# A change to a kernel

A Trainium2 kernel in raw Bass. Each change is traced through the code before it is run; then its result is given, and at the end why.

## The inputs

From the reference program:

~~~python
kernel_name = 'mk_dlrm_tower_d1_rec_r8_325c94'
~~~

The reference program's inputs, by name, type and shape:

~~~text
dense_ctx: float32 [2048, 16]
ids: int32 [2048, 40]
tbl_0: float32 [12500, 64]
tbl_1: float32 [1250, 64]
tbl_2: float32 [1250, 64]
tbl_3: float32 [125000, 64]
tbl_4: float32 [1250, 64]
tbl_5: float32 [12500, 64]
tbl_6: float32 [125000, 64]
tbl_7: float32 [1000, 64]
tbl_8: float32 [1000, 64]
tbl_9: float32 [125000, 64]
tbl_10: float32 [12500, 64]
tbl_11: float32 [1250, 64]
tbl_12: float32 [12500, 64]
tbl_13: float32 [1250, 64]
tbl_14: float32 [1000, 64]
tbl_15: float32 [1250, 64]
tbl_16: float32 [1250, 64]
tbl_17: float32 [1250, 64]
tbl_18: float32 [1250, 64]
tbl_19: float32 [1250, 64]
tbl_20: float32 [1000, 64]
tbl_21: float32 [1000, 64]
tbl_22: float32 [1250, 64]
tbl_23: float32 [1000, 64]
tbl_24: float32 [1250, 64]
tbl_25: float32 [12500, 64]
tbl_26: float32 [12500, 64]
tbl_27: float32 [1250, 64]
tbl_28: float32 [1250, 64]
tbl_29: float32 [12500, 64]
tbl_30: float32 [1250, 64]
tbl_31: float32 [1000, 64]
tbl_32: float32 [1000, 64]
tbl_33: float32 [1000, 64]
tbl_34: float32 [1000, 64]
tbl_35: float32 [1250, 64]
tbl_36: float32 [1250, 64]
tbl_37: float32 [1000, 64]
tbl_38: float32 [1000, 64]
tbl_39: float32 [1250, 64]
W_top1: float32 [796, 512]
b_top1: float32 [512]
W_top2: float32 [512, 256]
b_top2: float32 [256]
W_top3: float32 [256, 1]
L0_rec_W: float32 [780, 64, 64]
~~~

## The kernel

This version passes the check below. Parts that the changes do not touch are left out, as marked.

~~~python
import concourse.bass as bass
import concourse.mybir as mybir
import numpy as np
from contextlib import ExitStack
B, F, D, DENSE = 2048, 40, 64, 16
N1, N2 = 512, 256
P128 = 128
SIZES = (512, 512, 512, 512)
GROUPS = len(SIZES)
GB = max(SIZES)
FIRST_ROW = [sum(SIZES[:_g]) for _g in range(GROUPS)]
TILES = [_s // P128 for _s in SIZES]
PAIRS = F // 2
JP = 4
J0 = PAIRS - JP
B_ROWS = 16
B_PAIRS = 2 * B_ROWS * 2 * JP
# ... lines 18 to 30 stand in the diff
RAMP_TO, A_LAST = 10, 8
def ramp_units(a_items, b_items):
    here = {k: max(HOT_US, 14.0 + 10.4 * (J0 - k)) for k in range(PAIRS)}
    out, a, i, now, act = [], 0, 0, HOT_US, HOT_US
    while a_items[a][1] >= RAMP_TO:
        a_here, b_here = here[a_items[a][1]], here[b_items[i][1]]
        if b_here <= now and act <= now + DVE_US:
            out.append((b_items[i], True))
            i, act, now = i + 1, max(act, now + DVE_US) + ACT_US, now + DVE_US
        elif a_here <= now:
            out.append((a_items[a], False))
            a, now = a + 1, now + A_US
        elif b_here <= now:
            out.append((b_items[i], False))
            i, now = i + 1, now + 2 * DVE_US
        else:
            now = min(a_here, b_here)
    a0, i0 = a, i
    apart = (len(a_items) - A_LAST - a0) / (len(b_items) - i0)
    while a < len(a_items) or i < len(b_items):
        if i < len(b_items) and a >= a0 + apart * (i - i0) and b_items[i][1] >= a_items[a][1]:
            out.append((b_items[i], i % 6 != 5))
            i += 1
        else:
            out.append((a_items[a], False))
# ... lines 56 to 63 stand in the diff
    for a, item in enumerate(a_items):
        out.append(item)
        while i < len(b_items) and a >= 2 + 1.74 * i:
            out.append(b_items[i])
            i += 1
    return out
GROUP_UNITS = [group_units(_g) for _g in range(GROUPS)]
# ... lines 71 to 81 stand in the diff
PART = 32
PART_ENDS = (QUADS - PART, QUADS)
# ... lines 84 to 90 stand in the diff
    return part, q - (PART_ENDS[part - 1] if part else 0)
def z_place(block, half):
    part, at = z_part(block // 4)
    return 32 * (block % 4) + at, 2 * part + half
# ... lines 95 to 116 left out
def on_act(i):
    if i < len(RAMP_SUMS):
        return RAMP_SUMS[i]
    return UNITS[B_AT[i]][1][1] == B_ROWS or i % 6 != 5
def on_pool(i):
    return i >= len(RAMP_SUMS) and not on_act(i)
def act_sums(i):
    return sum(on_act(x) for x in range(i))
def pool_sums(i):
    return sum(on_pool(x) for x in range(i))
# ... lines 127 to 133 stand in the diff
HALF = GB // 2
MLP_STEPS = N1 // P128 + N2 // P128 + 1
W_COLS, WB_COLS = 2 * D, 2 * JP * D
CHUNK, W_SLOTS = 10 * W_COLS, 3
def w_layout(g):
# ... lines 139 to 145 stand in the diff
            at += CHUNK - at % CHUNK
        place[item] = at
        at += cols
    return place, -(-at // CHUNK)
# ... lines 150 to 152 left out
W_SETS = [0, W_LOADS[0], W_LOADS[0] + W_LOADS[1]]
def w_of(n):
    g, unit = UNITS[n]
    at = W_PLACES[min(g, 1)][0][unit[:2] if unit[0] == "b" else unit]
# ... lines 157 to 162 stand in the diff
def cut_at(c, cut):
    if c < W_SLOTS:
        return 0
    first = W_LAST[c - W_SLOTS] + 1
    return min(first + W_APART * cut, W_FIRST[c] - 8) if cut else first
# ... lines 168 to 188 stand in the diff
    at = red_at((g + 1) * QUADS - 1)
    return at + 0.01 * (m + 1) if g == GROUPS - 1 else int(at) + 8.6 + MLP_APART * m
def pair_needed(step):
    return step[1] * PAIRS + PAIRS - 1 - UNITS[step[2]][1][1]
def mix_at(n):
    g, (_, k) = UNITS[n]
# ... lines 195 to 226 stand in the diff
            need = pair_needed(step)
            while pair <= need:
                while pair not in landed:
                    marks.append(None)
                    due = max(due, now) + GATHER_US + REST_US
                    pool = max(pool + GATHER_US, due)
                    if len(marks) == sum(gathers(m) for m in range(RUN_END, issued + 1)):
                        landed[issued] = pool + LAND_US
                        issued += 1
# ... lines 236 to 249 stand in the diff
            pool = max(pool, now) + SUM_US
        room = int(step_us(steps[at + 1]) / 1.9) if at + 1 < len(steps) else 0
        room = max(room, 1 + int((now - due) / SPACE_US[0]) if count["main"] < RAMP_UNITS else 0)
# ... lines 253 to 259 stand in the diff
                pool, due = max(pool + GATHER_US + PAUSE_US, now), due + SPACE_US[0]
            else:
                pool = max(pool + GATHER_US, now + 1.9 * extra)
                if extra + 1 >= room:
                    due = max(now + 1.9 * extra - 1.0, due) + SPACE_US[issued // PAIRS]
# ... lines 265 to 269 left out
PE_STEPS, GATHER_MARKS, POOL_SUMS = schedule()
TR_UNIT, _units = [], 0
for _s in PE_STEPS:
    if _s[0] == "main":
# ... lines 274 to 280 stand in the diff
    steps += [(TR_UNIT[min(r + 1, JP - 1)] + 0.30005 + 0.00001 * r, ("vn", 0, r)) for r in range(JP)]
    steps += [(red_at(g * QUADS + end - 1) + 0.00001, ("z", g, p)) for g in range(GROUPS)
# ... lines 283 to 288 stand in the diff
ACT_STEPS = act_order()
Z_STEPS = [s for s in ACT_STEPS if s[0] in ("z", "zb")]
Z_COUNT = {s: n + 1 for n, s in enumerate(Z_STEPS)}
def z_tiles(step):
# ... lines 293 to 299 stand in the diff
    AX = mybir.AxisListType
    ctx = ExitStack()
    with ctx:
        def sb(name, shape, dt=fp32):
# ... lines 304 to 310 stand in the diff
        PB = sb("PB", [P128, PB_SLOTS, 2, WB_COLS])
        zB = sb("zB", [P128, GB // P128, B_PAIRS + REST_COLS])
        z = sb("z", [P128, ZT, GB])
        w1s = sb("w1s", [P128, ZT, N1])
        w2s = sb("w2s", [P128, N1 // P128, N2])
        w3s = sb("w3s", [P128, N2 // P128])
        b1s = sb("b1s", [P128, N1 // P128])
# ... lines 318 to 323 stand in the diff
        ranks = sb("ranks", [P128, HOT_TILES])
        rest = sb("rest", [P128, 512])
        Ups = ctx.enter_context(nc.psum_tensor("Ups", [P128, U_SLOTS, 2, 512], fp32))
        Zps = ctx.enter_context(nc.psum_tensor("Zps", [P128, 2, 512], fp32))
        idx_loaded = sem("idx_loaded")
        idx_rest = sem("idx_rest")
        rested = sem("rested")
        consts_loaded = sem("consts_loaded")
        ranks_made = sem("ranks_made")
        ids_loaded = [sem(f"ids_loaded{n}") for n in range(2)]
        ids_zeroed = sem("ids_zeroed")
        ids_spread = sem("ids_spread")
        hot_loaded = [sem(f"hot_loaded{n}") for n in range(JP)]
        hot_made = sem("hot_made")
        hot_read = sem("hot_read")
        back_done = sem("back_done")
        vn_done = sem("vn_done")
        ident_zeroed = sem("ident_zeroed")
        ident_ready = sem("ident_ready")
        sel_zeroed = sem("sel_zeroed")
        sel_ready = sem("sel_ready")
        gathered = [sem(f"gathered{n}") for n in range(STAGE_SLOTS)]
        natural = [sem(f"natural{n}") for n in range(JP)]
        wf_loaded = [sem(f"wf_loaded{n}") for n in range(W_SLOTS)]
        dense_loaded = sem("dense_loaded")
        tr_done = sem("tr_done")
        main_done = sem("main_done")
        red_done = sem("red_done")
        ztr_done = sem("ztr_done")
        mlp_done = sem("mlp_done")
        mul_done = sem("mul_done")
        sums_act = sem("sums_act")
        sums_dve = sem("sums_dve")
# ... lines 357 to 362 stand in the diff
        z_done = sem("z_done")
        mlp_out = sem("mlp_out")
        y_written = sem("y_written")
        block = ctx.enter_context(nc.Block())
        def wait(eng, s, value):
            if value > 0:
                eng.wait_ge(s, value)
        def natural_rows(m, t):
            g, r = divmod(m, PAIRS)
# ... lines 372 to 386 stand in the diff
            j = 2 * (JP - 1 - r) + f
            table = tables[ORDER[2 * J0 + j]].rearrange("(p k) e -> p (k e)", k=HOT_TILES)
            for rows in (slice(0, HOT_CUT), slice(HOT_CUT, HOT_ROWS)):
                eng.dma_start(V[rows, HOT_TABLES + j, :], table[rows, :]).then_inc(hot_loaded[r], 16)
        @block.sync
        def _(sp):
            sp.dma_start(idx[:, :TILES[0], :], ids[:, :TILES[0], :]).then_inc(idx_loaded, 16)
            for r in range(JP):
                j = 2 * (JP - 1 - r)
                if r < 2:
                    ends = (j, j + 2) if r == 0 else (0, j + 2)
                    sp.wait_ge(ids_zeroed, r + 1)
# ... lines 399 to 404 stand in the diff
                g, (_, k) = UNITS[n]
                a, rows = A_INDEX[n], SIZES[g]
                wait_v(sp, g * PAIRS + PAIRS - 1 - k)
                wait(sp, red_done, quads_before(a))
                lo, hi = slice(0, D), slice(D, 2 * D)
                for to, b, source, at in ((hi, 0, hi, k), (lo, 0, lo, k + 1), (lo, 1, hi, k + 2), (hi, 1, lo, k + 3)):
                    sp.dma_start(P[to, a % P_SLOTS, b, :rows], V[source, v_slot(g, at), :rows]
                                 ).then_inc(mixed[D_AT.index(n) % 2], 16)
            for c, (group, load) in enumerate(CHUNKS):
                while mixes < len(D_AT) and mix_at(D_AT[mixes]) < cut_at(c, 0):
# ... lines 415 to 422 stand in the diff
                        (w3s[:, :], w3),
                        (b1s[:, :], b1),
                        (b2s[:, :], b2),
                    ):
                        sp.dma_start(dst, src).then_inc(consts_loaded, 16)
                for g in range(GROUPS):
                    if c == w_of(J_LAST[g])[0] + 4:
                        t0, at = FIRST_ROW[g] // P128, B_PAIRS + REST_PAIRS
                        wait(sp, ztr_done, 2 * g)
                        sp.wait_ge(rest_zeroed, 1)
                        sp.dma_start(zB[:, :TILES[g], at:at + DENSE], dense[:, t0:t0 + TILES[g], :]
                                     ).then_inc(dense_loaded, 16)
                x = W_SETS[min(group, 1)] + load
                for cut in range(W_CUTS):
                    at = cut * CHUNK // W_CUTS
                    while mixes < len(D_AT) and mix_at(D_AT[mixes]) < cut_at(c, cut):
# ... lines 439 to 445 stand in the diff
            for n in D_AT[mixes:]:
                mix(n)
            sp.wait_ge(y_written, 16 * GROUPS)
        @block.gpsimd
        def _(pool):
# ... lines 451 to 458 left out
            marks, rests, issued, summed = iter(GATHER_MARKS), 0, 0, 0
            def row_sums(i):
# ... lines 461 to 463 left out
                pool.wait_ge(mul_done, n + 1)
                wait(pool, ztr_done, 2 * g)
# ... lines 466 to 473 left out
                pool.tensor_tensor(zB[:, t, at:at + 4 * JP], p[:, :, 0], p[:, :, 1], ALU.add).then_inc(sums_pool, 1)
            for m in range(JP, GROUPS * PAIRS):
                g, r = divmod(m, PAIRS)
                if m == PAIRS:
# ... lines 478 to 485 stand in the diff
                            summed += 1
                        issued += m >= RUN_END
# ... lines 488 to 504 stand in the diff
        def _(act):
            for r in range(JP):
                hot_table(act, r, 0)
            for step in ACT_STEPS:
                kind, g, x = step
                if kind == "sum":
# ... lines 511 to 514 left out
                    if x == 0:
                        act.wait_ge(mul_done, n + 1)
                        wait(act, ztr_done, 2 * group)
                    p = PB[:, g % PB_SLOTS, b, D * j:D * j + D]
                    last = act.activation(p, p, ACT.Copy, accum_out=zB[:, t, at:at + 1])
                    if x == 2 * j_fields(k) - 1:
                        last.then_inc(sums_act, 1)
                    continue
                rows = SIZES[g]
                if kind == "v":
                    slot = U_AT[("tr", g, x)] % U_SLOTS
                    act.wait_ge(tr_done, x + 1)
                    act.copy(V[:, v_slot(g, PAIRS - 1 - x), :rows], Ups[:, slot, 0, :rows]).then_inc(v_done, 1)
                elif kind == "vn":
                    slot = U_AT[("back", 0, x)] % U_SLOTS
                    at = P128 * (JP - 1 - x)
# ... lines 531 to 537 stand in the diff
                    if g and 2 * x == H2:
                        act.wait_ge(y_written, 16 * g)
                    act.copy(z[:, 2 * x:2 * x + 2, :rows], Zps[:, :, :rows]).then_inc(z_done, 1)
                elif kind == "zb":
                    slot = U_AT[("ztr", g, x)] % U_SLOTS
# ... lines 543 to 545 left out
                    if x:
                        act.copy(z[:, ZT - 1, :HALF], Ups[:, slot, 0, :HALF]).then_inc(z_done, 1)
                    else:
                        act.copy(z[:, ZB_TILE:ZB_TILE + 2, :rows], Ups[:, slot, :, :rows]).then_inc(z_done, 1)
                else:
                    slot = U_AT[("mlp", g, x)] % U_SLOTS
# ... lines 552 to 561 left out
                    else:
                        act.copy(z[:, H2, :P128], out[:, :P128]).then_inc(mlp_out, 1)
                        act.wait_ge(mlp_out, (g + 1) * MLP_STEPS)
                        act.dma_start(y[FIRST_ROW[g]:FIRST_ROW[g] + rows, :].rearrange("(t n) o -> t (n o)", n=P128),
# ... lines 566 to 573 stand in the diff
            dve.wait_ge(sel_zeroed, 1)
            dve.memset(sel[:, 31:32], 1.0).then_inc(sel_ready, 1)
            dve.wait_ge(ranks_made, 1)
            for r in range(JP):
# ... lines 578 to 584 left out
                for x in range(HOT_TILES):
                    n = HOT_TILES * r + x
                    before, last = divmod(n - HOT_SLOTS, HOT_TILES)
                    if n >= HOT_SLOTS and last == HOT_TILES - 1:
                        dve.wait_ge(tr_done, before + 1)
                    elif n >= HOT_SLOTS:
                        dve.wait_ge(hot_read, (HOT_TILES - 1) * before + last + 1)
                    dve.tensor_scalar(hot(n), V[:HOT_ROWS, j:j + 2, :].bitcast(i32), ranks[:HOT_ROWS, x:x + 1], None,
                                      ALU.is_equal).then_inc(hot_made, 1)
            def row_sums(n):
# ... lines 595 to 597 left out
                dve.wait_ge(mul_done, n + 1)
                wait(dve, ztr_done, 2 * g)
# ... lines 600 to 602 left out
                                  ).then_inc(sums_dve, 1)
            owed, copied = None, PAIRS
            for n in range(TOTAL):
                while copied < GROUPS * PAIRS and TR_UNIT[copied] < n:
# ... lines 607 to 623 stand in the diff
                    elif i >= 0 and on_pool(i):
                        dve.wait_ge(sums_pool, pool_sums(i + 1))
                    elif i >= 0:
                        dve.wait_ge(sums_dve, dve_sums(i + 1))
                    if B_INDEX[n] == 0:
# ... lines 629 to 635 stand in the diff
                    if unit[0] == "d":
                        v = p
                        mix, turn = D_AT.index(n) % 2, D_AT.index(n) // 2
                        dve.wait_ge(mixed[mix], 16 * 4 * (turn + 1))
                    else:
                        jp = v_slot(g, unit[2])
                        v = V[:, jp:jp + 1, :rows].to_broadcast([P128, 2, rows])
                        wait(dve, red_done, quads_before(A_INDEX[n]))
                    dve.tensor_tensor(p, Ups[:, slot, :, :rows], v, ALU.mult).then_inc(mul_done, 1)
# ... lines 645 to 651 stand in the diff
            pe.wait_ge(ident_ready, 1)
            pe.wait_ge(sel_ready, 1)
            def wait_slot(step):
                at = U_AT[step] - U_SLOTS
                if at < 0:
                    return
                kind, g, x = U_USES[at]
                if kind == "main":
                    pe.wait_ge(mul_done, x + 1)
                elif kind == "tr":
# ... lines 662 to 667 stand in the diff
                    pe.wait_ge(mlp_out, g * MLP_STEPS + x + 1)
# ... lines 669 to 674 stand in the diff
                if kind == "tr" and (g, x) < (0, JP):
                    j = HOT_TABLES + 2 * (JP - 1 - x)
                    pe.wait_ge(hot_loaded[x], 16 * 4)
                    for c in range(HOT_TILES):
                        n = HOT_TILES * x + c
                        pe.wait_ge(hot_made, n + 1)
                        for f in range(2):
                            last = pe.matmul(Ups[D * f:D * f + D, slot, 0, :], V[:HOT_ROWS, j + f, D * c:D * c + D],
                                             hot(n)[:, f, :], start=c == 0, stop=c == HOT_TILES - 1)
# ... lines 684 to 689 stand in the diff
                        last = pe.transpose(Ups[:, slot, 0, P128 * t:P128 * (t + 1)],
                                            V[:, v_slot(0, PAIRS - 1 - x), P128 * t:P128 * (t + 1)], ident[:, :])
# ... lines 692 to 698 stand in the diff
                elif kind == "main":
                    unit = UNITS[x][1]
                    k = unit[1]
                    c, at = w_of(x)
                    pe.wait_ge(wf_loaded[c % W_SLOTS], 16 * W_CUTS * (c // W_SLOTS + 1))
                    wait_v(pe, g * PAIRS + PAIRS - 1 - k)
                    for strip in range(4):
                        out = slice(32 * strip, 32 * strip + 32)
                        for b in range(2):
                            rows = slice(D * b, D * b + D)
                            if unit[0] == "b":
                                r0 = P128 * unit[2] + 32 * strip
                                cols = D * j_fields(k)
                                last = pe.matmul(Ups[out, slot, b, :cols], V[rows, v_slot(g, k), r0:r0 + 32],
                                                 wf[rows, c % W_SLOTS, at:at + cols], start=True, stop=True)
                            else:
                                bank, pair = b, k
                                if unit[0] == "d":
                                    bank = int(b == strip // 2)
                                    pair = k + 2 * bank + b
                                last = pe.matmul(Ups[out, slot, bank, :size],
                                                 wf[rows, c % W_SLOTS, at + 32 * strip:at + 32 * strip + 32],
                                                 V[rows, v_slot(g, pair), :size], start=True, stop=True)
                    last.then_inc(main_done, 1)
                elif kind == "red":
                    part, at = z_part(x)
                    units = quad_units(g * QUADS + x)
                    pe.wait_ge(mul_done, units[-1] + 1)
                    if at == 0:
                        copied = ("z", g, part - 1) if part else ("z", g - 1, len(PART_ENDS) - 1)
                        wait(pe, z_done, Z_COUNT.get(copied, 0))
# ... lines 730 to 737 left out
                    last.then_inc(red_done, 1)
                elif kind == "ztr":
                    end = B0[g] + TILES[g] if x else B0[g + 1]
                    pe.wait_ge(sums_act, act_sums(end))
                    wait(pe, sums_dve, dve_sums(end))
                    wait(pe, sums_pool, pool_sums(end))
# ... lines 744 to 753 left out
                    last.then_inc(ztr_done, 1)
                elif x < 4:
# ... lines 756 to 767 left out
                    for b in range(2):
                        rows = slice(D * b, D * b + D)
                        last = pe.matmul(Ups[:, slot, b, :HALF], w1s[rows, ZT - 1, cols], z[rows, ZT - 1, :HALF],
                                         start=False, stop=True)
                    last.then_inc(mlp_done, 1)
                elif x < 6:
                    for k in range(4):
                        if x == 4:
                            pe.wait_ge(mlp_out, g * MLP_STEPS + k + 1)
                        last = pe.matmul(Ups[:, slot, 0, :size], w2s[:, k, P128 * (x - 4):P128 * (x - 3)],
                                         h1[:, k, :size], start=k == 0, stop=k == 3)
                    last.then_inc(mlp_done, 1)
                else:
                    for k in range(2):
                        pe.wait_ge(mlp_out, g * MLP_STEPS + 5 + k)
                        for t in range(TILES[g]):
                            last = pe.matmul(Ups[32 * t:32 * t + 1, slot, 0, :P128], w3s[:, k:k + 1],
                                             z[:, H2 + k, P128 * t:P128 * (t + 1)], start=k == 0, stop=k == 1)
                    last.then_inc(mlp_done, 1)
def kernel(**inputs):
    import concourse.bacc as bacc
    from concourse.bass_utils import run_bass_kernel_spmd
    W = np.asarray(inputs["L0_rec_W"])
    W1 = np.asarray(inputs["W_top1"])
    first = {}
    for i in range(F):
        first[i] = sum(F - 1 - a for a in range(i)) - i - 1
# ... lines 795 to 800 stand in the diff
        for item, at in places.items():
            at += W_SETS[g] * CHUNK
            if item[0] == "b":
                for b in range(2):
                    for j in range(j_fields(item[1])):
                        n, swapped = pair(2 * item[1] + b, F - j_fields(item[1]) + j)
                        wu[b, :, at + D * j:at + D * j + D] = W[n].T if swapped else W[n]
            else:
                for _, half, i, j, turned, rows in unit_pairs(item):
                    n, swapped = pair(i, j)
                    wu[rows, :, at + D * half:at + D * half + D] = W[n].T if turned != swapped else W[n]
    for n, item in enumerate(A_ITEMS):
        for block, half, i, j, _, _ in unit_pairs(item):
# ... lines 814 to 823 left out
    arrays = {
# ... lines 825 to 829 left out
        "w1": w1,
        "b1": np.ascontiguousarray(np.asarray(inputs["b_top1"]).reshape(-1, P128).T),
        "w2": np.ascontiguousarray(inputs["W_top2"]),
# ... lines 833 to 845 stand in the diff
~~~

## The check

Each version is built for the chip and then run in the instruction-level simulator with its race detector on. The run must end, and the outputs must be finite and agree with the reference within bounds. A version can fail by a data race, a semaphore race, a deadlock, NaN or inf, wrong values, a read of memory that it has not written, or a refusal by the build. The simulator fills memory that was never written with NaN and refuses most reads of bytes that still belong to an earlier tile. The race detector takes semaphore waits and drains, with what follows from them, as order. Queue order serves between TensorE's matmuls and transposes, except in the row-tile case below; on another engine it does not order a compute instruction's write after an earlier compute instruction's read, whatever the distance. It also counts as data races, when nothing orders them, two engines on one PSUM bank and 32-partition quadrant, reads included; two matmuls from different row tiles of one tiling mode into one bank and quadrant; and two Pool instructions in which different Q7 cores both read or both write the same 16 partitions, the cores being counted from each operand's start partition. A wait on an engine's compute instruction covers its earlier compute instructions. Most reads of SBUF or PSUM bytes last written under another tensor's name are refused, padding included.

## Change 1, to the kernel above

~~~diff
--- before.py
+++ after.py
@@ -18,13 +18,19 @@
 B_KEYS = B_ROWS + 1
 REST_PAIRS, REST_COLS = 4 * (JP - 1), D
 ORDER = list(range(F))
-for _a, _b in ((31, 35), (23, 36), (21, 39)):
-    ORDER[_a], ORDER[_b] = _b, _a
+T_KEYS, T_VOCAB = (11, 8), (1000, 1000)
+T_COLS, V_COLS = 2 * JP * D, 2 * JP * D + D
+T_TILES = [-(-_v // P128) for _v in T_VOCAB]
+TABS = [(_i, _x) for _i, _n in enumerate(T_TILES) for _x in range(_n)]
+ROWS = ("b", "t")
+for _a, _b in ((31, 35), (23, 36), (21, 39), (22, 7), (23, 8), (16, 14), (17, 20)):
+    ORDER[_a], ORDER[_b] = ORDER[_b], ORDER[_a]
 HOT_ROWS, HOT_TILES, HOT_CUT = 125, 8, 112
-HOT_IDS, HOT_TABLES = J0, J0 + 2 * JP
+V_RING = 20
+HOT_IDS, HOT_TABLES = V_RING - 2 * JP, V_RING - 4 * JP
 def row_items(k):
     last = J0 if k < B_KEYS else PAIRS
-    out = [("b", k)] if k < B_KEYS else []
+    out = [("t" if k in T_KEYS else "b", k)] if k < B_KEYS else []
     out += [("a", k, jp) for jp in range(last - 1, k, -1)]
     return out + ([("d", k)] if k % 4 == 0 else [])
 A_US, DVE_US, ACT_US, HOT_US = 1.33, 1.15, 3.83, 42.0
@@ -56,8 +62,8 @@
             a += 1
     return out
 def group_units(g):
-    a_items = [item for k in reversed(range(PAIRS)) for item in row_items(k) if item[0] != "b"]
-    b_items = [("b", k, t) for k in reversed(range(B_KEYS)) for t in range(TILES[g])]
+    a_items = [item for k in reversed(range(PAIRS)) for item in row_items(k) if item[0] not in ROWS]
+    b_items = [("t" if k in T_KEYS else "b", k, t) for k in reversed(range(B_KEYS)) for t in range(TILES[g])]
     if g == 0:
         return [item for item, _ in ramp_units(a_items, b_items)]
     out, i = [], 0
@@ -71,11 +77,12 @@
 U0 = [sum(len(_u) for _u in GROUP_UNITS[:_g]) for _g in range(GROUPS + 1)]
 UNITS = [(_g, _u) for _g in range(GROUPS) for _u in GROUP_UNITS[_g]]
 TOTAL = len(UNITS)
-A_AT = [_n for _n in range(TOTAL) if UNITS[_n][1][0] != "b"]
-B_AT = [_n for _n in range(TOTAL) if UNITS[_n][1][0] == "b"]
+A_AT = [_n for _n in range(TOTAL) if UNITS[_n][1][0] not in ROWS]
+B_AT = [_n for _n in range(TOTAL) if UNITS[_n][1][0] in ROWS]
+MAINS = [sum(UNITS[_x][1][0] != "t" for _x in range(_n)) for _n in range(TOTAL + 1)]
 A_INDEX = {_n: _a for _a, _n in enumerate(A_AT)}
 B_INDEX = {_n: _b for _b, _n in enumerate(B_AT)}
-A_ITEMS = [_u for _u in GROUP_UNITS[0] if _u[0] != "b"]
+A_ITEMS = [_u for _u in GROUP_UNITS[0] if _u[0] not in ROWS]
 A_COUNT = len(A_ITEMS)
 QUADS = (A_COUNT + 1) // 2
 D_AT = [_n for _n in range(TOTAL) if UNITS[_n][1][0] == "d"]
@@ -84,7 +91,7 @@
 ZB_TILE = 2 * len(PART_ENDS)
 ZT = ZB_TILE + 3
 H2 = ZB_TILE - 2
-RAMP_SUMS = [_act for _u, _act in ramp_units(A_ITEMS, [_u for _u in GROUP_UNITS[0] if _u[0] == "b"]) if _u[0] == "b"]
+RAMP_SUMS = [_act for _u, _act in ramp_units(A_ITEMS, [_u for _u in GROUP_UNITS[0] if _u[0] in ROWS]) if _u[0] in ROWS]
 B0 = [sum(B_KEYS * _t for _t in TILES[:_g]) for _g in range(GROUPS + 1)]
 def z_part(q):
     part = sum(q >= end for end in PART_ENDS)
@@ -127,7 +134,7 @@
 def dve_sums(i):
     return i - act_sums(i) - pool_sums(i)
 def v_slot(g, k):
-    return 2 * J0 + k - J0 if k >= J0 else g % 2 * J0 + k
+    return V_RING + k - J0 if k >= J0 else (J0 * g + J0 - 1 - k) % V_RING
 U_SLOTS, P_SLOTS, PB_SLOTS, STAGE_SLOTS = 3, 8, 3, 4
 HOT_SLOTS = P_SLOTS
 LAG = 3
@@ -139,7 +146,7 @@
     at, place = 0, {}
     for unit in GROUP_UNITS[g]:
         item = unit[:2] if unit[0] == "b" else unit
-        if item in place:
+        if unit[0] == "t" or item in place:
             continue
         cols = D * j_fields(item[1]) if item[0] == "b" else W_COLS
         if at % CHUNK + cols > CHUNK:
@@ -157,6 +164,8 @@
     return sum(W_LOADS[:g]) + at // CHUNK, at % CHUNK
 W_LAST, W_FIRST = {}, {}
 for _n in range(TOTAL):
+    if UNITS[_n][1][0] == "t":
+        continue
     W_LAST[w_of(_n)[0]] = _n
     W_FIRST.setdefault(w_of(_n)[0], _n)
 W_CUTS, W_APART, CONSTS_AT = 4, 2, W_SLOTS + 6
@@ -168,21 +177,41 @@
 J_LAST = [max(_n for _n in range(TOTAL) if UNITS[_n][0] == _g and UNITS[_n][1][1] >= J0) for _g in range(GROUPS)]
 def gathers(m):
     return 0 if m < JP else 2 * TILES[m // PAIRS]
-def stage_index(m):
-    g, r = divmod(m, PAIRS)
-    return g * (PAIRS - JP) + r - JP
+def from_table(m):
+    return PAIRS - 1 - m % PAIRS in T_KEYS
+STAGED = [_m for _m in range(GROUPS * PAIRS) if _m % PAIRS >= JP and not from_table(_m)]
+STAGE_INDEX = {_m: _x for _x, _m in enumerate(STAGED)}
+TABLED = [_m for _m in range(GROUPS * PAIRS) if from_table(_m)]
 def ring_count(m):
     g, r = divmod(m, PAIRS)
     if r < JP:
         return sum(gathers(x * PAIRS + r) for x in range(g + 1))
-    return sum(gathers(x) for x in range(m + 1)
-               if x % PAIRS >= JP and (stage_index(m) - stage_index(x)) % STAGE_SLOTS == 0)
+    return sum(gathers(x) for x in STAGED[STAGE_INDEX[m] % STAGE_SLOTS:STAGE_INDEX[m] + 1:STAGE_SLOTS])
+def pair_units(m):
+    g, r = divmod(m, PAIRS)
+    return [n for n in B_AT if UNITS[n][0] == g and UNITS[n][1][1] == PAIRS - 1 - r]
+def table_before(m):
+    x = TABLED.index(m)
+    return TABLED[x - 1] if x else None
 RUN_END, TIES_US, RAMP_UNITS = JP + 4, 40.0, 60
-HOT_STEPS = [("tr", 0, 0)] + [s for _r in range(1, JP) for s in (("tr", 0, _r), ("back", 0, _r - 1))] + [("back", 0, JP - 1)]
+HOT_TABS, TAB_FROM, TAB_APART = 8, 2.2, 3.0
+def hot_steps():
+    out, done = [], 0
+    for r in range(JP):
+        out.append(("tr", 0, r))
+        if r:
+            out.append(("back", 0, r - 1))
+        while done * JP < HOT_TABS * (r + 1):
+            out.append(("tab", 0, done))
+            done += 1
+    return out + [("back", 0, JP - 1)]
+HOT_STEPS = hot_steps()
 MLP_APART = 10
 def red_at(q):
     late = 1 if q % QUADS == PART_ENDS[0] else 0
     return min(quad_units(q)[-1] + LAG + 0.1 + late, TOTAL - 0.4 + 0.0001 * q)
+def tab_at(n):
+    return TAB_FROM + TAB_APART * (n - HOT_TABS)
 def ztr_at(g, x):
     return B_AT[B0[g + 1] - 1] + 7.2 - 8 * x
 def mlp_at(g, m):
@@ -195,32 +224,44 @@
     free = quads_before(A_INDEX[n])
     return max(n - 4, TR_UNIT[g * PAIRS + PAIRS - 1 - k] + 0.31, red_at(free - 1) + 0.01 if free else 0)
 def tr_before(m):
-    before = stage_index(m) - STAGE_SLOTS
-    if m % PAIRS < JP or before < 0:
+    if m % PAIRS < JP:
         return 0
-    return before // (PAIRS - JP) * PAIRS + before % (PAIRS - JP) + JP + 1
-def stage_free(m, transposed):
-    return transposed >= tr_before(m) and (m % PAIRS or m < 2 * PAIRS or transposed >= 0)
+    if from_table(m):
+        return 0 if table_before(m) is None else table_before(m) + 1
+    before = STAGE_INDEX[m] - STAGE_SLOTS
+    return 0 if before < 0 else STAGED[before] + 1
+def stage_free(m, transposed, units):
+    last = pair_units(table_before(m))[-1] + 4 if from_table(m) and table_before(m) is not None else 0
+    return transposed >= tr_before(m) and units >= last
+def v_before(m):
+    g, r = divmod(m, PAIRS)
+    if r < JP:
+        return J_LAST[g - 1] + 1 if g else 0
+    back = r - JP - V_RING + J0 * g
+    return U0[back // J0 + 1] if back >= 0 else 0
 SUM_US = 3.0
-STEP_US = {"main": 0.885, "red": 0.885, "tr": 0.65, "ztr": 1.0}
+STEP_US = {"main": 0.885, "red": 0.885, "tr": 0.65, "ztr": 1.0, "tab": 0.885}
 GATHER_US, PAUSE_US, REST_US, LAND_US = 1.25, 0.2, 0.6, 6.0
 SPACE_US = (1.5, 1.6, 1.7, 1.8)
 def step_us(step):
     if step[0] == "mlp":
         return 6.15 if step[2] < 4 else 3.6 if step[2] < 6 else 0.7
+    if step[0] == "main" and UNITS[step[2]][1][0] == "t":
+        return 0.0
     return STEP_US[step[0]]
 def schedule():
     steps = [(n, ("main", UNITS[n][0], n)) for n in range(TOTAL)]
     steps += [(red_at(q), ("red", *divmod(q, QUADS))) for q in range(GROUPS * QUADS)]
     steps += [(ztr_at(g, x), ("ztr", g, x)) for g in range(GROUPS) for x in range(2)]
     steps += [(mlp_at(g, m), ("mlp", g, m)) for g in range(GROUPS) for m in range(MLP_STEPS)]
+    steps += [(tab_at(n), ("tab", 0, n)) for n in range(HOT_TABS, len(TABS))]
     steps = [s for _, s in sorted(steps, key=lambda x: x[0])]
     landed, end = {}, 5.0
     for m in range(RUN_END):
         end += gathers(m) * GATHER_US
         landed[m] = end + 2.2
     owed, sums = [], []
-    out, marks, count, now, due, pair = list(HOT_STEPS), [], {"main": 0, "red": 0, "mlp": 0, "ztr": 0}, HOT_US, TIES_US, JP
+    out, marks, count, now, due, pair = list(HOT_STEPS), [], {"main": 0, "red": 0, "mlp": 0, "ztr": 0, "tab": 0}, HOT_US, TIES_US, JP
     issued, pool = RUN_END, end
     for at, step in enumerate(steps):
         if step[0] == "main":
@@ -236,14 +277,14 @@
                 now = max(now, landed[pair]) + STEP_US["tr"] + (1.3 if pair == need else 0)
                 out.append(("tr", *divmod(pair, PAIRS)))
                 pair += 1
-        if pair < issued and landed[pair] <= now and (pair < 2 * PAIRS or count["main"] >= U0[pair // PAIRS - 1] + 4):
+        if pair < issued and landed[pair] <= now and count["main"] >= v_before(pair) + (4 if pair >= PAIRS else 0):
             out.append(("tr", *divmod(pair, PAIRS)))
             now += STEP_US["tr"]
             pair += 1
         out.append(step)
         now += step_us(step)
         count[step[0]] += 1
-        if step[0] == "main" and UNITS[step[2]][1][0] == "b" and on_pool(B_INDEX[step[2]]):
+        if step[0] == "main" and UNITS[step[2]][1][0] in ROWS and on_pool(B_INDEX[step[2]]):
             owed.append((now + 2.0, B_INDEX[step[2]]))
         while owed and owed[0][0] <= now:
             sums.append((owed.pop(0)[1], len(marks)))
@@ -253,7 +294,7 @@
         if due > now + (0.9 if room > 1 else 0):
             continue
         for extra in range(max(room, 1)):
-            if issued == GROUPS * PAIRS or step[0] == "ztr" or not stage_free(issued, pair):
+            if issued == GROUPS * PAIRS or step[0] in ("ztr", "tab") or not stage_free(issued, pair, count["main"]):
                 break
             marks.append(None if extra else (step[0], count[step[0]]))
             if count["main"] < RAMP_UNITS:
@@ -274,7 +315,7 @@
         _units += 1
     elif _s[0] == "tr":
         TR_UNIT.append(_units - 0.5 + 0.0001 * len(TR_UNIT))
-U_USES = [s for s in PE_STEPS if s[0] != "red"]
+U_USES = [s for s in PE_STEPS if s[0] != "red" and not (s[0] == "main" and UNITS[s[2]][1][0] == "t")]
 U_AT = {s: k for k, s in enumerate(U_USES)}
 def act_order():
     steps = [(TR_UNIT[m] + 0.3, ("v", 0, m)) for m in range(PAIRS)]
@@ -283,6 +324,8 @@
               for p, end in enumerate(PART_ENDS)]
     steps += [(B_AT[i] + 1.5 + 0.2 * j, ("sum", i, j)) for i in range(len(B_AT)) if on_act(i)
               for j in range(2 * j_fields(UNITS[B_AT[i]][1][1]))]
+    steps += [(TR_UNIT[n * JP // HOT_TABS] + 0.30004 if n < HOT_TABS else tab_at(n) + 0.00001, ("tab", 0, n))
+              for n in range(len(TABS))]
     steps += [(ztr_at(g, x) + 0.00001, ("zb", g, x)) for g in range(GROUPS) for x in range(2)]
     steps += [(mlp_at(g, m) + 0.00001, ("mlp", g, m)) for g in range(GROUPS) for m in range(MLP_STEPS)]
     return [s for _, s in sorted(steps, key=lambda x: x[0])]
@@ -293,7 +336,7 @@
     if step[0] == "z":
         return (2 * step[2], 2 * step[2] + 1)
     return () if step[2] else (ZB_TILE, ZB_TILE + 1)
-def build(nc, ids, ids_hot, tables, dense, w_units, w1, b1, w2, b2, w3, y):
+def build(nc, ids, ids_hot, tables, dense, w_units, w1, b1, w2, b2, w3, y, t_in, t_rows):
     fp32, i32 = mybir.dt.float32, mybir.dt.int32
     ALU = mybir.AluOpType
     ACT = mybir.ActivationFunctionType
@@ -304,7 +347,7 @@
             return ctx.enter_context(nc.sbuf_tensor(name, shape, dt))
         def sem(name):
             return ctx.enter_context(nc.semaphore(name))
-        V = sb("V", [P128, 2 * J0 + JP, GB])
+        V = sb("V", [P128, V_RING + JP, GB])
         VN = sb("VN", [P128, 2, GB // P128, WB_COLS])
         wf = sb("wf", [P128, W_SLOTS, CHUNK])
         P = sb("P", [P128, P_SLOTS, 2, GB])
@@ -318,6 +361,7 @@
         b2s = sb("b2s", [P128, N2 // P128])
         h1 = sb("h1", [P128, N1 // P128, GB])
         stage = sb("stage", [P128, STAGE_SLOTS, GB // P128, P128])
+        UT = sb("UT", [P128, GB // P128 * 2 * V_COLS + P128])
         idx = sb("idx", [P128, B // P128, F], i32)
         ident = sb("ident", [P128, P128])
         sel = sb("sel", [P128, 63])
@@ -357,6 +401,12 @@
         sums_pool = sem("sums_pool")
         halved = sem("halved")
         rest_zeroed = sem("rest_zeroed")
+        tab_loaded = [sem(f"tab_loaded{n}") for n in range(len(T_KEYS))]
+        tab_done = sem("tab_done")
+        tab_copied = sem("tab_copied")
+        tab_stored = [sem(f"tab_stored{n}") for n in range(4)]
+        rows_stored = sem("rows_stored")
+        tabled = [sem(f"tabled{n}") for n in range(GB // P128)]
         v_done = sem("v_done")
         v_copied = sem("v_copied")
         mixed = [sem(f"mixed{n}") for n in range(2)]
@@ -372,15 +422,32 @@
             if r < JP:
                 at = P128 * (JP - 1 - r)
                 return VN[:, g % 2, t, at:at + P128]
-            return stage[:, stage_index(m) % STAGE_SLOTS, t, :]
+            if from_table(m):
+                at = 2 * V_COLS * t + T_COLS
+                return UT[:, at:at + P128]
+            return stage[:, STAGE_INDEX[m] % STAGE_SLOTS, t, :]
         def wait_v(eng, m):
             if m < PAIRS:
                 eng.wait_ge(v_done, m + 1)
             else:
                 eng.wait_ge(v_copied, m - PAIRS + 1)
-        def landed(m):
+        def landed(m, t):
             r = m % PAIRS
-            return natural[r] if r < JP else gathered[stage_index(m) % STAGE_SLOTS]
+            return natural[r] if r < JP else tabled[t] if from_table(m) else gathered[STAGE_INDEX[m] % STAGE_SLOTS]
+        def wait_landed(eng, m):
+            if from_table(m):
+                for t in range(TILES[m // PAIRS]):
+                    eng.wait_ge(tabled[t], 16 * 2 * (TABLED.index(m) + 1))
+            else:
+                eng.wait_ge(landed(m, 0), 16 * ring_count(m))
+        def table_in(i):
+            return w1s[:, :, :].rearrange("p k n -> p (k n)")[:, 1792 * (i % 2):1792 * (i % 2) + 1792]
+        def table_out(n):
+            at = 2 * (n % 2)
+            return h1[:, at:at + 2, :] if n % 4 < 2 else z[:, 2 + at:4 + at, :]
+        def wait_stored(eng, tiles):
+            for x in range(4):
+                wait(eng, tab_stored[x], 16 * 2 * len(range(x, tiles, 4)))
         def hot(n):
             return P[:HOT_ROWS, n % HOT_SLOTS, :, :]
         def hot_table(eng, r, f):
@@ -399,6 +466,14 @@
                     sp.dma_start(V[0:P128:32, HOT_IDS + ends[0]:HOT_IDS + ends[1], :].bitcast(i32),
                                  ids_hot[ends[0]:ends[1], :].partition_broadcast(4)).then_inc(ids_loaded[r], 16)
                 hot_table(sp, r, 1)
+                if r == 0:
+                    for i in range(min(2, len(T_KEYS))):
+                        cols = T_COLS + P128 * T_TILES[i]
+                        sp.dma_start(table_in(i)[:, :cols], t_in[i]).then_inc(tab_loaded[i], 16)
+            for i, k in enumerate(T_KEYS):
+                for f in range(2):
+                    sp.dma_start(t_rows[i][f][:, T_COLS * (1 - f):T_COLS * (1 - f) + D],
+                                 tables[ORDER[2 * k + f]][:, :]).then_inc(rows_stored, 16)
             sp.dma_start(idx[:, TILES[0]:, :], ids[:, TILES[0]:, :]).then_inc(idx_rest, 16)
             mixes = 0
             def mix(n):
@@ -415,8 +490,9 @@
                     mix(D_AT[mixes])
                     mixes += 1
                 if c >= W_SLOTS:
-                    sp.wait_ge(main_done, cut_at(c, 0))
+                    sp.wait_ge(main_done, MAINS[cut_at(c, 0)])
                 if c == CONSTS_AT:
+                    sp.wait_ge(tab_done, len(TABS))
                     for dst, src in (
                         (w1s[:, :, :], w1),
                         (w2s[:, :, :], w2.rearrange("(k p) n -> p k n", p=P128)),
@@ -439,7 +515,7 @@
                         mix(D_AT[mixes])
                         mixes += 1
                     if c >= W_SLOTS and cut:
-                        sp.wait_ge(main_done, cut_at(c, cut))
+                        sp.wait_ge(main_done, MAINS[cut_at(c, cut)])
                     sp.dma_start(wf[:, c % W_SLOTS, at:at + CHUNK // W_CUTS],
                                  w_units[:, x * CHUNK + at:x * CHUNK + at + CHUNK // W_CUTS]
                                  ).then_inc(wf_loaded[c % W_SLOTS], 16)
@@ -478,8 +554,14 @@
                     pool.wait_ge(idx_rest, 16)
                 if r == 0 and g > 1:
                     pool.wait_ge(mul_done, U0[g - 1])
+                if m == TABLED[0]:
+                    pool.wait_ge(rows_stored, 16 * 2 * len(T_KEYS))
+                if g == 0 and from_table(m):
+                    wait_stored(pool, sum(T_TILES[:T_KEYS.index(PAIRS - 1 - r) + 1]))
                 wait(pool, tr_done, tr_before(m))
                 for t in range(TILES[g]):
+                    if from_table(m) and table_before(m) is not None:
+                        pool.wait_ge(mul_done, pair_units(table_before(m))[t] + 1)
                     for f in range(2):
                         while m >= RUN_END and summed < len(POOL_SUMS) and POOL_SUMS[summed][1] <= issued:
                             row_sums(POOL_SUMS[summed][0])
@@ -488,17 +570,23 @@
                         mark = next(marks) if m >= RUN_END else None
                         if mark:
                             kind, count = mark
+                            count = MAINS[count] if kind == "main" else count
                             pool.wait_ge({"main": main_done, "red": red_done, "mlp": mlp_done}[kind], count)
                         elif m >= RUN_END:
                             rests += 1
                             pool.memset(rest[:, :] if m >= PAIRS else rest[:, :P128], 0.0).then_inc(rested, 1)
                             pool.wait_ge(rested, rests)
                         field = ORDER[2 * (PAIRS - 1 - r) + f]
+                        if from_table(m):
+                            at = V_COLS * (2 * t + f)
+                            to, rows = UT[:, at:at + V_COLS], t_rows[T_KEYS.index(PAIRS - 1 - r)][f]
+                        else:
+                            to, rows = natural_rows(m, t)[:, D * f:D * f + D], tables[field]
                         pool.indirect_dma_start(
-                            out=natural_rows(m, t)[:, D * f:D * f + D], out_offset=None, in_=tables[field][:, :],
+                            out=to, out_offset=None, in_=rows[:, :],
                             in_offset=bass.IndirectOffsetOnAxis(
                                 ap=idx[:, FIRST_ROW[g] // P128 + t, field:field + 1], axis=0),
-                        ).then_inc(landed(m), 16)
+                        ).then_inc(landed(m, t), 16)
             for i, _ in POOL_SUMS[summed:]:
                 row_sums(i)
         @block.scalar
@@ -531,7 +619,23 @@
                     act.wait_ge(back_done, x + 1)
                     act.copy(VN[:, 0, :, at:at + P128],
                              Ups[:, slot, 0, :].rearrange("p (t e) -> p t e", e=P128)).then_inc(vn_done, 1)
+                elif kind == "tab":
+                    i, tile = TABS[x]
+                    slot = U_AT[step] % U_SLOTS
+                    act.wait_ge(tab_done, x + 1)
+                    wait(act, tab_stored[x % 4], 16 * 2 * (x // 4))
+                    act.copy(table_out(x), Ups[:, slot, :, :]).then_inc(tab_copied, 1)
+                    act.wait_ge(tab_copied, x + 1)
+                    ids_here = min(P128, T_VOCAB[i] - P128 * tile)
+                    for f in range(2):
+                        act.dma_start(t_rows[i][f][P128 * tile:P128 * tile + ids_here, D * f:D * f + T_COLS],
+                                      table_out(x)[:ids_here, f, :]).then_inc(tab_stored[x % 4], 16)
+                    if i + 2 < len(T_KEYS) and tile == T_TILES[i] - 1:
+                        cols = T_COLS + P128 * T_TILES[i + 2]
+                        act.dma_start(table_in(i + 2)[:, :cols], t_in[i + 2]).then_inc(tab_loaded[i + 2], 16)
                 elif kind == "z":
+                    if g == 0 and x == 0:
+                        wait_stored(act, len(TABS))
                     act.wait_ge(red_done, g * QUADS + PART_ENDS[x])
                     if g:
                         act.wait_ge(mlp_done, (g - 1) * MLP_STEPS + 4)
@@ -566,8 +670,8 @@
                                       z[0:P128:32, H2, :P128]).then_inc(y_written, 16)
         @block.vector
         def _(dve):
-            first = HOT_TABLES - 2
-            dve.memset(V[:, first:HOT_TABLES, :], 0.0).then_inc(ids_zeroed, 1)
+            first = HOT_IDS + 2 * JP - 2
+            dve.memset(V[:, first:first + 2, :], 0.0).then_inc(ids_zeroed, 1)
             dve.memset(V[:, HOT_IDS:first, :], 0.0).then_inc(ids_zeroed, 1)
             dve.memset(zB[:, :, B_PAIRS:], 0.0).then_inc(rest_zeroed, 1)
             dve.memset(sel[:, :], 0.0).then_inc(sel_zeroed, 1)
@@ -607,17 +711,18 @@
                     g, r = divmod(copied, PAIRS)
                     slot = U_AT[("tr", g, r)] % U_SLOTS
                     dve.wait_ge(tr_done, copied + 1)
-                    if r < JP:
-                        dve.wait_ge(mul_done, J_LAST[g - 1] + 1)
-                    elif g > 1:
-                        dve.wait_ge(mul_done, U0[g - 1])
+                    wait(dve, mul_done, v_before(copied))
                     dve.tensor_copy(V[:, v_slot(g, PAIRS - 1 - r), :SIZES[g]], Ups[:, slot, 0, :SIZES[g]]
                                     ).then_inc(v_copied, 1)
                     copied += 1
                 g, unit = UNITS[n]
-                rows, slot, k = SIZES[g], U_AT[("main", g, n)] % U_SLOTS, unit[1]
-                dve.wait_ge(main_done, n + 1)
-                if unit[0] == "b":
+                rows, k = SIZES[g], unit[1]
+                if unit[0] == "t":
+                    dve.wait_ge(tabled[unit[2]], 16 * 2 * (TABLED.index(g * PAIRS + PAIRS - 1 - k) + 1))
+                else:
+                    slot = U_AT[("main", g, n)] % U_SLOTS
+                    dve.wait_ge(main_done, MAINS[n + 1])
+                if unit[0] in ROWS:
                     i = B_INDEX[n] - PB_SLOTS
                     if i >= 0 and on_act(i):
                         dve.wait_ge(sums_act, act_sums(i + 1))
@@ -629,7 +734,10 @@
                         dve.wait_ge(vn_done, JP)
                     cols = D * j_fields(k)
                     v = VN[:, g % 2, unit[2]:unit[2] + 1, WB_COLS - cols:].to_broadcast([P128, 2, cols])
-                    dve.tensor_tensor(PB[:, B_INDEX[n] % PB_SLOTS, :, :cols], Ups[:, slot, :, :cols], v, ALU.mult
+                    at = 2 * V_COLS * unit[2]
+                    u = UT[:, at:at + 2 * T_COLS + 2 * P128].rearrange("p (b c) -> p b c", b=2)[:, :, :cols]
+                    dve.tensor_tensor(PB[:, B_INDEX[n] % PB_SLOTS, :, :cols],
+                                      u if unit[0] == "t" else Ups[:, slot, :, :cols], v, ALU.mult
                                       ).then_inc(mul_done, 1)
                 else:
                     p = P[:, A_INDEX[n] % P_SLOTS, :, :rows]
@@ -645,7 +753,7 @@
                 if owed is not None:
                     row_sums(owed)
                 owed = None
-                if unit[0] == "b" and not on_act(B_INDEX[n]) and not on_pool(B_INDEX[n]):
+                if unit[0] in ROWS and not on_act(B_INDEX[n]) and not on_pool(B_INDEX[n]):
                     owed = n
         @block.tensor
         def _(pe):
@@ -662,6 +770,8 @@
                     wait_v(pe, g * PAIRS + x)
                 elif kind == "back":
                     pe.wait_ge(vn_done, x + 1)
+                elif kind == "tab":
+                    pe.wait_ge(tab_copied, x + 1)
                 elif kind == "ztr":
                     pe.wait_ge(z_done, Z_COUNT[("zb", g, x)])
                 else:
@@ -669,6 +779,8 @@
             for step in PE_STEPS:
                 kind, g, x = step
                 size = SIZES[g]
+                if kind == "main" and UNITS[x][1][0] == "t":
+                    continue
                 if kind != "red":
                     wait_slot(step)
                     slot = U_AT[step] % U_SLOTS
@@ -684,6 +796,16 @@
                         if c < HOT_TILES - 1:
                             last.then_inc(hot_read, 1)
                     last.then_inc(tr_done, 1)
+                elif kind == "tab":
+                    i, tile = TABS[x]
+                    pe.wait_ge(tab_loaded[i], 16)
+                    for strip in range(4):
+                        out, at = slice(32 * strip, 32 * strip + 32), T_COLS + P128 * tile + 32 * strip
+                        for f in range(2):
+                            rows = slice(D * f, D * f + D)
+                            last = pe.matmul(Ups[out, slot, f, :], table_in(i)[rows, at:at + 32], table_in(i)[rows, :T_COLS],
+                                             start=True, stop=True)
+                    last.then_inc(tab_done, 1)
                 elif kind == "back":
                     pe.wait_ge(v_done, x + 1)
                     for t in range(TILES[0]):
@@ -692,7 +814,7 @@
                     last.then_inc(back_done, 1)
                 elif kind == "tr":
                     m = g * PAIRS + x
-                    pe.wait_ge(landed(m), 16 * ring_count(m))
+                    wait_landed(pe, m)
                     for t in range(TILES[g]):
                         last = pe.transpose(Ups[:, slot, 0, P128 * t:P128 * (t + 1)], natural_rows(m, t), ident[:, :])
                     last.then_inc(tr_done, 1)
@@ -795,6 +917,15 @@
     def pair(a, b):
         i, j = min(ORDER[a], ORDER[b]), max(ORDER[a], ORDER[b])
         return first[i] + j, ORDER[a] > ORDER[b]
+    t_in = []
+    for k, rows, tiles in zip(T_KEYS, T_VOCAB, T_TILES):
+        both = np.zeros((2, D, T_COLS + P128 * tiles), W.dtype)
+        for f in range(2):
+            for j in range(2 * JP):
+                n, swapped = pair(2 * k + f, 2 * J0 + j)
+                both[f, :, D * j:D * j + D] = W[n].T if swapped else W[n]
+            both[f, :, T_COLS:T_COLS + rows] = np.asarray(inputs[f"tbl_{ORDER[2 * k + f]}"]).T
+        t_in.append(both.reshape(P128, -1))
     wu = np.zeros((2, D, W_SETS[-1] * CHUNK), W.dtype)
     w1 = np.zeros((P128, ZT, N1), W1.dtype)
     for g, (places, _) in enumerate(W_PLACES):
@@ -833,13 +964,17 @@
         "b2": np.ascontiguousarray(np.asarray(inputs["b_top2"]).reshape(-1, P128).T),
         "w3": np.ascontiguousarray(np.asarray(inputs["W_top3"]).reshape(-1, P128).T),
     }
+    for i, both in enumerate(t_in):
+        arrays[f"t_in{i}"] = both
     for f in range(F):
         arrays[f"tbl_{f}"] = np.ascontiguousarray(inputs[f"tbl_{f}"])
     nc = bacc.Bacc("TRN2", target_bir_lowering=False, num_devices=1)
     t = {k: nc.dram_tensor(k, a.shape, mybir.dt.from_np(a.dtype), kind="ExternalInput").ap()
          for k, a in arrays.items()}
     y = nc.dram_tensor("y", [B, 1], mybir.dt.float32, kind="ExternalOutput").ap()
+    t_rows = [[nc.dram_tensor(f"t_rows{i}_{f}", [rows, V_COLS], mybir.dt.float32).ap() for f in range(2)]
+              for i, rows in enumerate(T_VOCAB)]
     build(nc, t["ids"], t["ids_hot"], [t[f"tbl_{f}"] for f in range(F)], t["dense"], t["w_units"], t["w1"], t["b1"],
-          t["w2"], t["b2"], t["w3"], y)
+          t["w2"], t["b2"], t["w3"], y, [t[f"t_in{i}"] for i in range(len(T_KEYS))], t_rows)
     r = run_bass_kernel_spmd(nc, [arrays], core_ids=[0])
     return r.results[0]["y"]
~~~

### Trace

1. The hunks in order.
   - Constants: `T_KEYS = (11, 8)`, `T_COLS` 512, `V_COLS` 576, `T_TILES` [8, 8], 16 entries in `TABS`, four more `ORDER` swaps, V ring of 20 (`HOT_IDS` 12, `HOT_TABLES` 4), item kind "t".
   - Unit lists: `ROWS` filters, `MAINS`, `RAMP_SUMS`.
   - `v_slot` becomes a ring; `w_layout`, `W_LAST` and `W_FIRST` skip "t".
   - Scheduling: `STAGED`, `TABLED`, `pair_units`, `table_before`, `hot_steps`, `tab_at`, `tr_before`, `stage_free`, `v_before`, "tab" steps, `U_USES`, ACT steps.
   - Buffers: `V` smaller, `UT` new; semaphores `tab_loaded`, `tab_done`, `tab_copied`, `tab_stored`, `rows_stored`, `tabled`.
   - Helpers: `natural_rows`, `landed`, `wait_landed`, `table_in` (w1s), `table_out` (h1, z).
   - SP: table inputs, row copies into DRAM `t_rows`, waits through `MAINS`, `tab_done` before the constants.
   - Pool: 576-column gathers from `t_rows` into `UT`, with waits on `rows_stored`, `tab_stored`, `mul_done`.
   - ACT: "tab" copy and stores. DVE: memset range, `v_before`, "t" multiply from `UT`. PE: "tab" matmuls, "t" skipped. Host: `t_in`, `t_rows`.

2. Space. `V` goes from 36 to 24 slots of 2048 B, 24576 B less per partition. `UT` is 4*2*576+128 = 4736 fp32, 18944 B. The total falls.

3. Layout of `UT`. For f=0 a row holds U at 0:512 and the embedding at 512:576. For f=1 the embedding is at 0:64 and U at 64:576. In `UT`, tile t starts at 1152t, so `natural_rows` at 1152t+512 covers both embeddings. The DVE view splits 1280 columns into two of 640, so b=1 starts at 576+64. At t=3 the end is 3456+1280 = 4736, in bounds. Layout closes.

4. Does the shared use of `w1s`, `h1` and `z` collide? `table_in` takes 1536 of 1792 columns, two halves of 3584. The load of `w1` follows `sp.wait_ge(tab_done, len(TABS))`. `table_out` cycles h1[0:2], h1[2:4], z[2:4], z[4:6]; tile x waits `tab_stored[x % 4]` at 32*(x//4), both stores of the previous user. ACT waits for all stores before the step ("z", 0, 0). Tile 15 is at 23.2 while `red_at(31)` lies past unit 62, so that wait has all its stores behind it. The value 64 that Pool waits for is reached only by tiles 0 to 7, since tile 8 itself waits for 64. No semaphore ambiguity here.

5. "tab" matmuls: f=0 uses rows 0-63 and bank 0 of the slot, f=1 rows 64-127 and bank 1. `Ups[out, slot, f, :]` keeps the row tiles in different banks. N is 512, one bank. `wait_slot` has a branch on `tab_copied`. Closed.

6. V ring. Group 0 pair k goes to slot 15-k. m=8 (k=11) overwrites slot 4, a hot table read by `tr` 3; ACT's copy waits `tr_done` 9. Slots 12-19 held hot ids, which DVE read before `hot_made`, waited by those same steps. Closed.

7. `UT` has one buffer, used in turn by `TABLED` = 8, 11, 28, 31, ... Pool, before the gather of tile t of m=11, does `pool.wait_ge(mul_done, pair_units(table_before(m))[t] + 1)`. `table_before(11)` is 8, whose units are ("t", 11, 0..3) of group 0. Question: do those units come before the first unit that needs pair k=8, that is m=11?

8. A items by k, cumulative. k=18: 1; k=17: 3; k=16: d, 4; k=15: none; k=14: 5; k=13: 7; k=12: three and d, 11; k=11: 15; k=10: 20; k=9: 26. So A index 26 is ("a", 8, 15). B items come four per k from k=16, so k=11 holds b indices 20 to 23.

9. Ramp of group 0 by hand, now=act=42.
   - b0 (now 43.15), a0, a1, a2, b1 (48.29), a3, a4, a5, b2 (53.43), a6 (54.76).
   - k=12 is due at 55.6: b3 unaided (57.06, adding b-time 2.3), b4 (58.21), a7, a8, a9, b5 (63.35), a10 (64.68).
   - k=11 due at 66: b6 (66.98), b7 (68.13), a11-a13, b8 (73.27), a14 (74.6).
   - k=10 due at 76.4: b9 (76.9), b10 (78.05), a15-a17, b11 (83.19), a18, a19.
   The ramp ends with a0=20, i0=12, and `apart` = (128-8-20)/(68-12) = 1.786.
   b20 needs a >= 20+1.786*8 = 34.3, b23 needs a >= 39.6. A index 26 is therefore placed before every ("t", 11, t).

10. Group 1 gives the same without any timing model: `a >= 2 + 1.74 * i` places b20 after A index 37 and b23 after index 43, still well after index 26, which needs m=31, whose gather waits for the group's ("t", 11, t).

11. Follow group 0.
   - Before the unit ("a", 8, 15), `schedule` has need = 19-8 = 11. Its forced branch `while pair not in landed` issues gathers without calling `stage_free`, and then places ("tr", 0, 11) before the unit. So the host schedule completes, but the order is fixed.
   - PE at ("tr", 0, 11) runs `eng.wait_ge(tabled[t], 16 * 2 * (TABLED.index(m) + 1))`, i.e. 64 on `tabled[0]`. m=8 supplies 32. The other 32 come only from m=11's gathers.
   - Pool waits before them for `mul_done` of ("t", 11, 0) plus one.
   - DVE takes units in order. At ("a", 8, 15) it executes `dve.wait_ge(main_done, MAINS[n + 1])`, which PE has not produced because it is at the transpose. ("t", 11, 0) is later in DVE's stream.
   PE waits for Pool, Pool for DVE, DVE for PE.

12. Could the "t" unit escape because it needs no matmul? No: it skips PE, but DVE still issues it inside `for n in range(TOTAL)`, with `mul_done` indexed by n. Could the transpose be placed later? No: the unit's own `wait_v(pe, ... 19 - k)` needs V for m=11 anyway, so moving the transpose would not free it.

13. Earlier cycles: Pool at m=8 waits for tiles 0-7, which are all in `hot_steps` ahead of any main unit. Tiles 8-15, needed at m=11, sit by unit 24, before ("a", 8, 15) at about unit 40. These do not block, so the stop is at m=11.

14. Weighing. Layout, banks, scratch reuse and store counts close on the printed lines. Host lines left out cannot change the order of units. The cycle among PE, Pool and DVE holds on every schedule, in group 0 and again in each later group. The forecast is a deadlock at the gather of pair 11 into `UT`.

Verdict before the run: it deadlocks (chance of passing: 4 in 100).

### Result

The version deadlocked.

~~~text
DeadlockException: Deadlock detected!
simulate(): machine quiescent with 18 timeline(s) still parked — deadlock:
  Core 0: PE waits for PL, PL waits for DVE, DVE waits for PE.
  Core 0: PE is stuck at I-11586 (EventSemaphore, just before kernel.py:819): tabled0 (Sem153) is 32 and must be >= 64. PL I-1027 (DMACopy, kernel.py:585) would add 16, but comes 2 instructions after I-1023, where PL is stuck; 13 more instructions would add to it.
  Core 0: PL is stuck at I-1023 (Memset, kernel.py:577): mul_done (Sem138) is 42 and must be >= 56. DVE I-8261 (TensorTensor, kernel.py:752) would add 1, but comes 1 instruction after I-8260, where DVE is stuck; 741 more instructions would add 
~~~

## Trying a fix

Steps 7 to 11 found it. `tabled0` 32 of 64 is PE at pair 11; `mul_done` 42 is DVE at ("a", 8, 15), and 56 is ("t", 11, 0), unit 55, for Pool. The second key needs a first use after those units: 5 does, from A index 51.

~~~diff
--- before.py
+++ after.py
@@ -19,10 +19,10 @@
 REST_PAIRS, REST_COLS = 4 * (JP - 1), D
 ORDER = list(range(F))
-T_KEYS, T_VOCAB = (11, 8), (1000, 1000)
+T_KEYS, T_VOCAB = (11, 5), (1000, 1000)
 T_COLS, V_COLS = 2 * JP * D, 2 * JP * D + D
 T_TILES = [-(-_v // P128) for _v in T_VOCAB]
 TABS = [(_i, _x) for _i, _n in enumerate(T_TILES) for _x in range(_n)]
 ROWS = ("b", "t")
-for _a, _b in ((31, 35), (23, 36), (21, 39), (22, 7), (23, 8), (16, 14), (17, 20)):
+for _a, _b in ((31, 35), (23, 36), (21, 39), (22, 7), (23, 8), (10, 14), (11, 20)):
     ORDER[_a], ORDER[_b] = ORDER[_b], ORDER[_a]
 HOT_ROWS, HOT_TILES, HOT_CUT = 125, 8, 112
@@ -561,6 +561,4 @@
                 wait(pool, tr_done, tr_before(m))
                 for t in range(TILES[g]):
-                    if from_table(m) and table_before(m) is not None:
-                        pool.wait_ge(mul_done, pair_units(table_before(m))[t] + 1)
                     for f in range(2):
                         while m >= RUN_END and summed < len(POOL_SUMS) and POOL_SUMS[summed][1] <= issued:
@@ -568,4 +566,6 @@
                             summed += 1
                         issued += m >= RUN_END
+                        if f == 0 and from_table(m) and table_before(m) is not None:
+                            pool.wait_ge(mul_done, pair_units(table_before(m))[t] + 1)
                         mark = next(marks) if m >= RUN_END else None
                         if mark:
~~~

The last ("t", 11, t) follows A index 40 at most in group 0 and 43 later, before index 51. Fields 14 and 20 move with the key, so `T_VOCAB` holds. Pool now makes its due sums before the `mul_done` wait, since DVE may need them to reach that unit. Space is unchanged. Weight chunks from key 8 on are packed anew, and SP's order or a fault hidden so far remains the risk. Chance of passing: 70 in 100.

The patched version passed the check.

The pass confirms that key 5, first needed at A index 51, leaves room for key 11's four "t" units in all groups; the patched version was not run on a chip. It cures the ring and weakens no wait. The change keeps two table keys, with 5 in place of 8. The moved `mul_done` wait was not tested alone. `wait(pool, tr_done, tr_before(m))` still stands ahead of due sums, a place to mend if gathers run further ahead.

## Why change 1 failed

A single reused buffer puts a bound on program order: the units that release `UT` have to come before the first unit that needs the next table pair. Before the change, the pairs after the first four of each group went through four `stage` slots, and a slot was released by `tr_done` of an earlier transpose alone, never by a DVE multiply further on. A chip would hang as well: the waits in the code are cyclic and no timing satisfies them (not run).

The trace in hindsight. The forecast was right, by the cause the message shows. Steps 7 to 11 decided it. Recounts agree: the ramp ends at a=20, i=12, and `apart` is 1.786. The unit that step 13 puts at about 40 is unit 42, as the message's `mul_done` shows. The result confirms that Pool stops at the gather for key 8, m=11. Step 14's "again in each later group" follows from step 10, since the four groups have one size and `group_units` gives groups 1 to 3 the same list; the failing run itself stopped in group 0. The patched version passed with the key moved.

To carry over. When gathers into a single reused buffer wait for the last user's units, locate those units in every engine's program order, and check that they precede the first unit that needs the next gather's data.
